# A change to a kernel

A Trainium2 kernel in raw Bass. Each change is traced through the code before it is run; then its result is given, and at the end why.

## The inputs

From the reference program:

~~~python
kernel_name = 'mk_adaln_d1_jaxref_r4_f8030c'
_drawn_inputs = setup_inputs
def setup_inputs(seed: int=0):
    np.random.seed(seed)
    _w = jnp.asarray
    def _L0_attn_setup():
        import jax, jax.numpy as jnp
        import numpy as np
        BATCH, SEQ, D_MODEL, D_STATE = (4, 1024, 512, 256)
        key = jax.random.key(seed)
        kx, kb, kc = jax.random.split(key, 3)
        x = jax.random.normal(kx, (BATCH, SEQ, D_MODEL), dtype=jnp.float32)
        B = jax.random.normal(kb, (D_STATE, D_MODEL), dtype=jnp.float32) * 0.01
        C = jax.random.normal(kc, (D_MODEL, D_STATE), dtype=jnp.float32) * 0.01
        D = jnp.zeros((D_MODEL,), dtype=jnp.float32)
        return {'x': x, 'B': B, 'C': C, 'D': D}
    _L0_attn_in = _L0_attn_setup()
    def _L0_ffn_setup():
        import jax, jax.numpy as jnp
        import numpy as np
        E = 8
        K = 2
        DIM = 512
        INTER = 352
        N_SHARED = 2
        STD = 0.02
        key = jax.random.key(seed)
        ks = jax.random.split(key, 9)
        B, S = (2, 512)
        return {'x': jax.random.normal(ks[0], (B, S, DIM), dtype=jnp.float32), 'gate_w': jax.random.normal(ks[1], (E, DIM), dtype=jnp.float32) * STD, 'router_bias': jnp.zeros((E,), dtype=jnp.float32), 'W1': jax.random.normal(ks[2], (E, DIM, INTER), dtype=jnp.float32) * STD, 'W3': jax.random.normal(ks[3], (E, DIM, INTER), dtype=jnp.float32) * STD, 'W2': jax.random.normal(ks[4], (E, INTER, DIM), dtype=jnp.float32) * STD, 'sw1': jax.random.normal(ks[5], (N_SHARED * INTER, DIM), dtype=jnp.float32) * STD, 'sw3': jax.random.normal(ks[6], (N_SHARED * INTER, DIM), dtype=jnp.float32) * STD, 'sw2': jax.random.normal(ks[7], (DIM, N_SHARED * INTER), dtype=jnp.float32) * STD}
    _L0_ffn_in = _L0_ffn_setup()
    _L0_c = _w((lambda *s: np.random.randn(*s).astype(np.float32) * 0.05)(1, 512))
    _L0_wmod = _w((lambda *s: np.random.randn(*s).astype(np.float32) * 0.05)(512, 6 * 512) * 512 ** (-0.5))
    _d = {'L0_attn_x': _L0_attn_in['x'], 'L0_attn_B': _L0_attn_in['B'], 'L0_attn_C': _L0_attn_in['C'], 'L0_attn_D': _L0_attn_in['D'], 'L0_ffn_gate_w': _L0_ffn_in['gate_w'], 'L0_ffn_router_bias': _L0_ffn_in['router_bias'], 'L0_ffn_W1': _L0_ffn_in['W1'], 'L0_ffn_W3': _L0_ffn_in['W3'], 'L0_ffn_W2': _L0_ffn_in['W2'], 'L0_ffn_sw1': _L0_ffn_in['sw1'], 'L0_ffn_sw3': _L0_ffn_in['sw3'], 'L0_ffn_sw2': _L0_ffn_in['sw2'], 'L0_c': _L0_c, 'L0_wmod': _L0_wmod}
    _x0 = _d['L0_attn_x']
    _d['L0_attn_x'] = jax.random.normal(jax.random.fold_in(jax.random.key(seed), 1), (1, 2048, 512), dtype=_x0.dtype)
    del _x0
    return _d
def setup_inputs(seed=0):
    import zlib
    import numpy as np
    out = dict(_drawn_inputs(seed))
    spreads = {'L0_attn_D': (0.0, 0.325), 'L0_ffn_router_bias': (0.0, 0.8)}
    factors = {'L0_attn_B': 6.532,
     'L0_attn_C': 6.521,
     'L0_ffn_gate_w': 8.0,
     'L0_ffn_W1': 7.96,
     'L0_ffn_W3': 7.806,
     'L0_ffn_W2': 7.794,
     'L0_ffn_sw1': 3.999,
     'L0_ffn_sw3': 3.911,
     'L0_ffn_sw2': 3.904}
    for name, (base, spread) in spreads.items():
        noise = np.random.default_rng([zlib.crc32(name.encode()), seed]).standard_normal(out[name].shape)
        drawn = base * np.exp(spread * noise) if base else spread * noise
        out[name] = jnp.asarray(drawn.astype(out[name].dtype))
    for name, factor in factors.items():
        out[name] = (out[name] * factor).astype(out[name].dtype)
    return out
~~~

## The kernel

This version passes the check below. Parts that the changes do not touch are left out, as marked.

~~~python
from contextlib import ExitStack
import concourse.bass as bass
from concourse import mybir
F32 = mybir.dt.float32
F32R = mybir.dt.float32r
BF16 = mybir.dt.bfloat16
I32 = mybir.dt.int32
U32 = mybir.dt.uint32
ALU = mybir.AluOpType
ACT = mybir.ActivationFunctionType
AX = mybir.AxisListType
P = 128
T, D, N, F, E = 2048, 512, 256, 352, 8
KD, KN = D // P, N // P
NT = T // P
NP = NT // 2
KF = -(-F // P)
FP = KF * P
UP = 2 * F
WSZ = KD * UP + KF * D
WDN = KD * UP
PIECES = [(0, WDN // 2), (WDN // 2, WDN), (WDN, WSZ)]
NW = len(PIECES)
SMAX = 2 * T // P + E
# ... lines 25 to 31 stand in the diff
EPS = 1e-5
BIG = 3.0e38
_sizes = [("ident", P), ("tri", P), ("ones", P), ("io", 2 * E), ("io8", 2 * E), ("eoff", E),
          ("steps", SMAX), ("thr", NT), ("even", SMAX // 2), ("jseq", E + 2), ("jseq0", E + 2),
          ("par", E + 4)]
COL, _at = {}, 0
for _n, _s in _sizes:
    COL[_n] = (_at, _at + _s)
    _at += _s
CW = _at
TB_ROW, TB_OFF = 0, SMAX
TB_NEED = TB_OFF + SMAX + 1
TB_ORDER = TB_NEED + SMAX + 1
# ... lines 45 to 50 left out
def build(nc, x, ccol, wmod, bt, ct, dvec, gwt, rb, w_all, consts, out):
# ... lines 52 to 54 left out
    with ExitStack() as ctx:
        def sb(name, shape, dt=F32):
            return ctx.enter_context(nc.sbuf_tensor(name, shape, dt))
        def sem(name):
            return ctx.enter_context(nc.semaphore(name))
        bank = [ctx.enter_context(nc.psum_tensor(f"bank{i}", [P, 512], F32)) for i in range(8)]
        cst = sb("cst", [P, CW])
        def const(name):
            return cst[:, COL[name][0]:COL[name][1]]
        ident = const("ident")
        tri_b = sb("tri_b", [P, P], BF16)
        ones_b = sb("ones_b", [P, P], BF16)
        x_all = sb("x_all", [P, NT, D])
# ... lines 68 to 88 left out
        thi = sb("thi", [P, KD, 2 * P], F32R)
        tlo = sb("tlo", [P, KD, 2 * P], F32R)
        st = sb("st", [P, KN, 2 * P])
        shi = sb("shi", [P, KN, 2 * P], F32R)
        slo = sb("slo", [P, KN, 2 * P], F32R)
        xtf = sb("xtf", [P, 2, D])
        bn1 = sb("bn1", [P, 2, 6])
        bn2 = sb("bn2", [P, 2, 6])
        mv1 = sb("mv1", [P, 2, 2])
        mv2 = sb("mv2", [P, 2, 2])
        ve1 = sb("ve1", [P, 2])
        ve2 = sb("ve2", [P, 2])
        rs1 = sb("rs1", [P, 2])
# ... lines 102 to 113 stand in the diff
        sw = sb("sw", [P, 2, NT])
        den = sb("den", [P, NT])
        wts = sb("wts", [P, NT, 2])
        pos = sb("pos", [P, NT, 2])
        nE = sb("nE", [P, E])
        idx = [[sb(f"idx{j}{k}", [P, 1], U32) for k in range(2)] for j in range(2)]
        tr = sb("tr", [1, SMAX])
        ev = sb("ev", [1, SMAX // 2])
        ti = sb("ti", [1, TBW], I32)
        tl = sb("tl", [P, E])
        cum = sb("cum", [P, E])
        base = sb("base", [P, E])
        ne = sb("ne", [1, E])
# ... lines 127 to 141 left out
        btr = xtf[:, :, :].rearrange("p b d -> p (b d)").rearrange("p (k n) -> p k n", k=KD)
# ... lines 143 to 145 left out
        ring = [x_all[:, NT // 2 + r * KD:NT // 2 + (r + 1) * KD, :] for r in range(2)] + [
# ... lines 147 to 176 left out
        s_tanh = sem("s_tanh")
# ... lines 178 to 191 left out
        s_rt = sem("s_rt")
# ... lines 193 to 209 left out
        def iterations(eng, body, first=0):
            for it in range(first, 5):
                body(it, it, it)
            with eng.Fori(5, NP) as it:
                body(it, 5, NP - 1)
            for it in range(NP, NP + 4):
# ... lines 216 to 230 left out
        def pairs_of_b(eng):
            return eng.value_load(ti[0:1, TB_ITERS:TB_ITERS + 1], min_val=NP - 2, max_val=SMAX // 2 - 2) + 2
        def is_last(lo):
            return int(lo == NP + 2)
        def live(lag, lo, hi):
            return lo - lag >= 0 and hi - lag < NP
        def routes(lo, hi):
            return lo - 4 >= 0 and hi - 4 < NP - 1
# ... lines 239 to 243 left out
        def steps(eng, iters, step):
# ... lines 245 to 253 left out
            with eng.Fori(2, NP - 1) as c:
                for j in range(2):
                    step(iters + c, j, c, False)
            for j in range(2):
                step(iters + (NP - 1), j, NP - 1, j == 1)
        @block.sync
        def _(sp):
# ... lines 261 to 275 left out
            sp.dma_start(dbc, dvec.to_broadcast([P, D])).then_inc(l_attn, 16)
# ... lines 277 to 284 left out
            sp.dma_start(rbias[:, :], rb.to_broadcast([P, E])).then_inc(l_gate, 16)
            sp.wait_ge(pchain, 3)
            sp.dma_start(ys[SMIN * P:, :].rearrange("(s p) d -> p s d", p=P),
                         zrow[:, :].unsqueeze(1).to_broadcast([P, SMAX - SMIN, D])).then_inc(s_pad, 16)
# ... lines 289 to 292 left out
            def body(it, lo, hi):
# ... lines 294 to 301 left out
                if is_last(lo):
                    sp.wait_ge(s_nat, NP * 16)
                    sp.wait_ge(s_xd, NP)
                    sp.dma_start(hrow[1], hs[(NP - 1) * 2 * P:NP * 2 * P, :].rearrange("(b p) d -> p b d", p=P)
# ... lines 306 to 319 left out
            sp.wait_ge(s_scat, 64 * NP)
# ... lines 321 to 323 left out
            sp.wait_ge(s_h2T, NP)
# ... lines 325 to 360 left out
            with sp.Fori(1, NP - 2) as c:
# ... lines 362 to 364 left out
            next_c(iters + (NP - 2), 0, NT - 1)
            store_out(NP - 3, 1)
            for c in (NP - 2, NP - 1):
                for j in range(2):
                    store_out(c, j)
            for j in range(2):
                sp.wait_ge(q["C", "ydma"][j], 16 * NP)
        @block.gpsimd
        def _(pool):
# ... lines 374 to 394 left out
            def with_d(it, lo, hi):
                if live(1, lo, hi):
# ... lines 397 to 400 left out
                    for j in range(2):
                        pool.tensor_tensor(tmpa[:, j, :], tbuf[:, j, :], a12[:, 0, :], ALU.mult).then_inc(s_xa, 1)
                    pool.wait_ge(s_xa, p * 2 + 2)
                    for j in range(2):
                        pool.tensor_tensor(tmpa[:, j, :], tmpa[:, j, :], a12[:, 1, :], ALU.add).then_inc(s_xb, 1)
                    pool.wait_ge(s_xb, p * 2 + 2)
                    xp = x_all[:, bass.ds(p * 2, 2), :]
                    pool.tensor_tensor(xp, xp, tmpa[:, :, :], ALU.add).then_inc(s_xd, 1)
            def body(it, lo, hi):
                if lo > 1:
                    with_d(it, lo, hi)
                if live(2, lo, hi):
                    p = it - 2
                    pool.wait_ge(s_st2, p * 2 + 2)
                    pool.tensor_tensor(ve2[:, :], mv2[:, :, 1], eps_t[:, :], ALU.add).then_inc(s_ve2, 1)
# ... lines 416 to 419 left out
                if live(0, lo, hi):
                    pool.wait_ge(s_st1, it * 2 + 2)
                    pool.tensor_tensor(ve1[:, :], mv1[:, :, 1], eps_t[:, :], ALU.add).then_inc(s_ve1, 1)
# ... lines 423 to 431 left out
                def scatter(p, last):
                    landed, known = 16 if last else value(pool, p * 16 + 16), value(pool, p * KR + KR)
                    pool.wait_ge(s_fold, 1)
                    pool.wait_ge(s_hrow[last], landed)
                    pool.wait_ge(s_rt, known)
                    for j in range(2):
                        for k in range(2):
                            pool.indirect_dma_start(
                                xs[:, :], bass.IndirectOffsetOnAxis(ap=idx4[last][:, 2 * j + k:2 * j + k + 1], axis=0),
                                hrow[last][:, j, :], None).then_inc(s_scat, 16)
                if is_last(lo):
                    scatter(it - 4, 0)
                    scatter(it - 3, 1)
                if routes(lo, hi) and not is_last(lo):
                    scatter(it - 4, 0)
                if lo in (NP, NP + 1):
                    low(1, WSZ, [[0, 1], [2]][lo - NP])
# ... lines 449 to 451 left out
            for n in range(KN):
                pool.tensor_tensor(cga[:, n, :], cga[:, n, :], mods[:, 2, :], ALU.mult).then_inc(s_cga, 1)
            pool.tensor_tensor(a12[:, 0, :], dbc, mods[:, 2, :], ALU.mult).then_inc(s_a12, 1)
            pool.wait_ge(s_a12, 1)
            pool.tensor_tensor(a12[:, 1, :], a12[:, 0, :], mods[:, 0, :], ALU.mult).then_inc(s_a12, 1)
            pool.wait_ge(s_a12, 2)
            pool.tensor_tensor(a12[:, 0, :], a12[:, 0, :], mods[:, 1, :], ALU.mult).then_inc(s_a12, 1)
# ... lines 459 to 464 left out
            pool.tensor_tensor(down_a, down_a, mods[:, 5, :].unsqueeze(1).to_broadcast([P, KF, D]),
                               ALU.mult).then_inc(s_w2g, 1)
# ... lines 467 to 474 left out
            fetch(table(TB_ORDER + 1, 0, E), 0, lambda: pool.wait_ge(q["A", "dn"], NT))
# ... lines 476 to 488 left out
            def gather(i, j, first):
# ... lines 490 to 494 left out
                for k, dst in ((0, tbuf), (1, xtf)):
# ... lines 496 to 500 left out
            with pool.Fori(1, NP) as i:
# ... lines 502 to 504 left out
        def _(act):
            def hidden(p, j, lo):
# ... lines 507 to 511 left out
                if not is_last(lo):
# ... lines 513 to 524 left out
            def body(it, lo, hi):
# ... lines 526 to 533 left out
                                       ACT.Copy).then_inc(s_thi, 1)
                    if lo == 1:
                        first_weights(0)
                        first_weights(1)
                if live(3, lo, hi):
                    p = it - 3
                    act.wait_ge(s_h2T, p + 1)
                    if lo > 3:
                        act.wait_ge(q["A", "up"], p * 2)
                    for j in range(2):
                        act.activation(xah[:, j, :], bank[4 + j][:, :], ACT.Copy).then_inc(q["A", "xhi"], 1)
                        if is_last(lo):
                            act.activation(xtf[:, j, :], bank[4 + j][:, :], ACT.Copy).then_inc(s_xtf, 1)
# ... lines 547 to 553 stand in the diff
                    hidden(p, 0, lo)
                if live(1, lo, hi):
                    p = it - 1
                    act.wait_ge(s_stp, p + 1)
                    if lo > 1:
                        act.wait_ge(s_slo, p)
                    else:
                        act.wait_ge(s_fold, 1)
                        act.wait_ge(s_a12, 1)
                    for n in range(KN):
                        act.activation(st[:, n, :], bank[6][:, n * 2 * P:(n + 1) * 2 * P], ACT.Tanh,
                                       bias=bsa[:, n:n + 1]).then_inc(s_tanh, 1)
                    act.wait_ge(s_tanh, p * 2 + 2)
# ... lines 567 to 569 left out
                if is_last(lo):
                    pad(act, E - PAD_ACT, E, s_pad_act)
                if live(3, lo, hi):
                    hidden(it - 3, 1, lo)
                    if not is_last(lo):
                        p = it - 3
                        act.wait_ge(s_lg, p * 2 + 2)
                        act.activation(sc[:, bass.ds(p * 2, 2), :], lg[:, bass.ds(p * 2, 2), :],
# ... lines 578 to 580 left out
            def modulation(i):
                m = WM[i]
                act.wait_ge(s_mod, i + 1)
                act.activation(mods[:, m, :], bank[i % 2][:, :], ACT.Identity,
                               bias=const("ones")[:, 0:1] if m in (1, 4) else zrow[:, 0:1]).then_inc(s_modc, 1)
# ... lines 586 to 619 left out
            act.wait_ge(s_stp, NP)
# ... lines 621 to 625 left out
        def _(pe):
            def product(dst, pairs):
                n = len(pairs)
                for m, (ah, al, bh, bl) in enumerate(pairs):
                    pe.matmul(dst, ah, bh, start=(m == 0), stop=False)
                    pe.matmul(dst, ah, bl, start=False, stop=False)
                    mm = pe.matmul(dst, al, bh, start=False, stop=(m == n - 1))
                return mm
            def modulation(i):
# ... lines 635 to 637 left out
                for k in range(KD):
                    mm = pe.matmul(bank[i % 2][:, :], silb[k], ring[i % 4][:, k, :],
                                   start=(k == 0), stop=(k == KD - 1))
                mm.then_inc(s_mod, 1)
# ... lines 642 to 645 left out
            for j in range(2):
                for k in range(KD):
                    mm = pe.transpose(bank[4 + j][:, k * P:(k + 1) * P], mods[:, j, k * P:(k + 1) * P], ident)
            mm.then_inc(s_colT, 1)
# ... lines 650 to 652 left out
            for n in range(KN):
                for k in range(KD):
                    mm = pe.matmul(bank[6][:, n:n + 1], btr[:, k, n * P:(n + 1) * P],
                                   cols[:, 0, k:k + 1], start=(k == 0), stop=(k == KD - 1))
            mm.then_inc(s_bsaT, 1)
            def transposes(dst, src):
                for k in range(KD):
                    mm = pe.transpose(dst[:, k * P:(k + 1) * P], src[:, k * P:(k + 1) * P], ident)
                return mm
            def up(sec, i, j, off, there=None):
                xh, xl = (xah, xal) if sec == "A" else (xbh, xbl)
                pe.wait_ge(q[sec, "xlo"], i * 2 + (j + 1))
                for m in range(KD):
# ... lines 666 to 668 left out
                    for h in range(2):
# ... lines 670 to 677 left out
                        mm = pe.matmul(dst, xl[:, j, a], wh, start=False, stop=(m == KD - 1))
                mm.then_inc(q[sec, "up"], 1)
            def down(sec, i, j, off, to, there=None):
# ... lines 681 to 683 left out
                for m in range(KF):
# ... lines 685 to 687 left out
                    dst = bank[to + j][:, :]
                    pe.matmul(dst, gth[:, a], wh, start=(m == 0), stop=False)
                    pe.matmul(dst, gth[:, a], wl, start=False, stop=False)
                    mm = pe.matmul(dst, gtl[:, a], wh, start=False, stop=(m == KF - 1))
                mm.then_inc(q[sec, "dn"], 1)
            def turn_g(dst):
                for m in range(KF):
                    mm = pe.transpose(dst[:, m * P:(m + 1) * P], gbuf[:, m * P:(m + 1) * P], ident)
                return mm
            def body(it, lo, hi):
                if live(1, lo, hi):
# ... lines 699 to 705 left out
                    for j in range(2):
                        mm = transposes(bank[2 + j], tbuf[:, j, :])
                    mm.then_inc(s_tT, 1)
                if live(3, lo, hi):
# ... lines 710 to 713 left out
                    for j in range(2):
                        mm = transposes(bank[4 + j], h2[:, j, :])
                    mm.then_inc(s_h2T, 1)
                if live(2, lo, hi):
                    p = it - 2
                    pe.wait_ge(s_slo, p + 1)
                    if lo > 2:
                        pe.wait_ge(s_x1, p * 2)
                    if lo == 3:
                        pe.wait_ge(s_modc, 6)
                    if lo > 3:
                        pe.wait_ge(q["A", "y"], (it - 4) * 2 + 1)
                    for j in range(2):
                        t = slice(j * P, (j + 1) * P)
                        mm = product(bank[j][:, :], [(shi[:, n, t], slo[:, n, t], chi[:, n, :], clo[:, n, :])
                                                     for n in range(KN)])
                    mm.then_inc(s_at, 1)
                def last_tile():
# ... lines 732 to 753 stand in the diff
                    if lo == hi == 3:
                        pe.wait_ge(w_ready, NW - 1)
                        pe.wait_ge(s_gwl, 1)
                    if live(1, lo, hi):
                        pe.wait_ge(s_tlo, (it - 1) * 2 + 2)
                    if lo > 3:
                        pe.wait_ge(q["A", "g"], (it - 3) * 2)
                        pe.wait_ge(s_lg, (it - 3) * 2)
                    up("A", it - 3, 0, 0)
                if live(2, lo, hi):
                    pe.wait_ge(s_x1, (it - 2) * 2 + 2)
# ... lines 765 to 771 stand in the diff
                    else:
                        pe.wait_ge(q["A", "xhi"], (it - 3) * 2 + 2)
                    pe.wait_ge(q["A", "g"], (it - 3) * 2 + 1)
                    turn_g(bank[4]).then_inc(q["A", "gt"], 1)
                if live(1, lo, hi):
                    p = it - 1
                    pe.wait_ge(s_thi, p * 2 + 2)
                    pe.wait_ge(s_tlo, p * 2 + 2)
                    if lo > 1:
                        pe.wait_ge(s_tanh, p * 2)
                    for n in range(KN):
                        t = slice(n * P, (n + 1) * P)
                        mm = product(bank[6][:, n * 2 * P:(n + 1) * 2 * P],
                                     [(bhi[:, k, t], blo[:, k, t], thi[:, k, :], tlo[:, k, :]) for k in range(KD)])
                    mm.then_inc(s_stp, 1)
                if live(3, lo, hi):
                    if not is_last(lo):
                        pe.wait_ge(s_lg, (it - 3) * 2 + 1)
                    up("A", it - 3, 1, 0)
                if live(3, lo, hi):
                    p = it - 3
                    if lo > 3:
                        pe.wait_ge(q["A", "y"], (it - 4) * 2 + 1)
                    if lo == hi == 3:
                        pe.wait_ge(w_ready, NW)
                    down("A", p, 0, 0, 0)
# ... lines 798 to 804 stand in the diff
            pe.wait_ge(s_foldc, 1)
            pe.wait_ge(s_modc, 5)
            pe.wait_ge(l_gate, 32)
            body(2, 2, 2)
            pe.wait_ge(s_x1, 2)
            modulation(5)
            iterations(pe, body, 3)
            def turn(i, j):
                pe.wait_ge(q["S", "xin"][j], i * 16 + 16)
                transposes(bank[j], xin[:, j, :]).then_inc(q["S", "xt"], 1)
            off_b = [pe.alloc_register(f"off_b{j}") for j in range(2)]
            need_up = [pe.alloc_register(f"need_up{k}") for k in range(2)]
# ... lines 817 to 823 left out
            def step(i, j, c, end):
                first, last = isinstance(i, int) and end, not isinstance(i, int) and end
                off = pe.snap(off_b[j], min_val=0, max_val=WSZ)
                if not last:
# ... lines 828 to 850 left out
            pe.wait_ge(q["A", "y"], NT)
            pe.wait_ge(q["A", "glo"], NT)
            pe.wait_ge(s_tlo, NT)
            pe.wait_ge(s_tanh, NT)
# ... lines 855 to 857 left out
            pe.wait_ge(q["C", "y"], NT - 2)
            down("S", iters + (NP - 1), 1, pe.snap(off_b[1], min_val=0, max_val=WSZ), 5)
        @block.vector
        def _(dve):
            count = [0]
            def link(ins, wait=True):
                count[0] += 1
                ins.then_inc(chain, 1)
                if wait:
                    dve.wait_ge(chain, count[0])
            dve.wait_ge(l_small, 32)
            link(dve.tensor_copy(tri_b[:, :], const("tri")))
            link(dve.tensor_copy(ones_b[:, :], const("ones")))
            dve.wait_ge(s_sil, 1)
            for k in range(KD):
                dve.tensor_scalar(silb[k], const("ones"), sil[:, k:k + 1], None, ALU.mult).then_inc(s_silb, 1)
            def guard(m, t, done):
                g, t1, t2 = mods[:, m, :], t[:, 0, :], t[:, 1, :]
                link(dve.tensor_scalar(t1, g, 0.0, 2.0, ALU.is_ge, ALU.mult))
# ... lines 877 to 883 stand in the diff
                if lo > 3 or j:
                    dve.wait_ge(q["A", "gt"], p * 2 + j)
                dve.tensor_tensor(gbuf[:, 0:F], s1[:, :], bank[3][:, 0:F], ALU.mult).then_inc(q["A", "g"], 1)
            def low_a(p, j, lo):
                dve.wait_ge(q["A", "ghi"], p * 2 + (j + 1))
                dve.tensor_tensor(gtl[:, :], bank[4 + j][:, 0:FP], gth[:, :].bitcast(F32),
                                  ALU.subtract).then_inc(q["A", "glo"], 1)
            def finish_a(p, j, lo):
                dve.wait_ge(q["A", "dn"], p * 2 + (j + 1))
                xt = x_all[:, bass.ds(p * 2 + j, 1), :].rearrange("p a d -> p (a d)")
                dve.tensor_tensor(xt, bank[j][:, :], xt, ALU.add).then_inc(q["A", "y"], 1)
# ... lines 895 to 902 stand in the diff
                        ins = dve.tensor_tensor(sel[:, :, :], sc[:, pair, :],
# ... lines 904 to 935 stand in the diff
                        ins = dve.tensor_scalar(rows_of_pair, pos[:, pair, :], 0.0, None, ALU.add)
                    ins.then_inc(s_rt, 1)
            r0 = slice(0, 1)
            S, J = SMAX, E + 2
            one = const("ones")[r0, 0:E]
            tl0 = tl[r0, :]
            total, last_n = cum[r0, E - 1:E], ordn[:, E - 1:E]
            steps_c = const("steps")[r0, :]
            def over(v, n):
                return v[r0, :].unsqueeze(1).to_broadcast([1, n, E])
            def per(c, n):
                return c.unsqueeze(2).to_broadcast([1, n, E])
# ... lines 948 to 950 left out
            nums = xtf[r0, 0, 0:S * E].rearrange("o (s e) -> o s e", e=E)
            done, used = (state[r0, S * E + n * J * E:S * E + (n + 1) * J * E].rearrange("o (s e) -> o s e", e=E)
                          for n in range(2))
            def table_rows():
                dve.wait_ge(s_rt, NP * KR)
                link(dve.tensor_tensor(nE[:, :], rbase[:, :], const("eoff"), ALU.subtract))
                b3 = big3[:, 0:E * NT].rearrange("p (e t) -> p e t", e=E)
                link(dve.tensor_tensor(b3, nE[:, :].unsqueeze(2).to_broadcast([P, E, NT]),
                                       const("thr").unsqueeze(1).to_broadcast([P, E, NT]), ALU.is_gt), False)
                dve.tensor_copy(ti[:, TB_N:TB_N + E], nE[r0, :]).then_inc(s_cnt, 1)
                dve.wait_ge(chain, count[0])
                link(dve.tensor_reduce(tl[:, :], b3, AX.X, ALU.add))
                link(dve.tensor_scalar(ne[:, :], tl0, 1.0, None, ALU.min), False)
                link(dve.tensor_tensor_scan(cum[:, :], const("ones")[:, 0:E], tl[:, :], 0.0, ALU.mult, ALU.add), False)
                link(dve.tensor_scalar(rmt[:, :], tl0, -float(P), float(R), ALU.mult, ALU.add))
                link(dve.tensor_copy(ne[:, 0:1], one[:, 0:1]), False)
                link(dve.tensor_tensor(ge, per(steps_c, S), over(cum, S), ALU.is_ge))
                link(dve.tensor_tensor_scan(ordn[:, :], one, ne[:, :], 0.0, ALU.mult, ALU.add), False)
                link(dve.tensor_tensor(rows, ge, over(rmt, S), ALU.mult), False)
                link(dve.tensor_tensor(nums, ge, over(ne, S), ALU.mult))
                link(dve.tensor_reduce(tr[:, :], rows, AX.X, ALU.add), False)
                link(dve.tensor_reduce(tq[:, 0:S], nums, AX.X, ALU.add), False)
                link(dve.tensor_copy(tq[:, S:S + 1], last_n))
                dve.scalar_tensor_tensor(ti[:, TB_ROW:TB_ROW + S], steps_c, float(P), tr[:, :],
                                         ALU.mult, ALU.add).then_inc(s_row, 1)
            def table_rest():
                link(dve.tensor_scalar(tqi[:, :], tq[:, :], 1.0, None, ALU.add), False)
                link(dve.tensor_scalar(ti[:, TB_NEED:TB_NEED + S], tq[:, 0:S], float(NW), float(NW),
                                       ALU.mult, ALU.add), False)
                link(dve.tensor_scalar(ti[:, TB_NEED + S:TB_NEED + S + 1], last_n, float(NW), float(NW),
                                       ALU.mult, ALU.add), False)
                link(dve.tensor_scalar(ev[:, :], const("even")[r0, :], total, None, ALU.is_lt))
                link(dve.tensor_scalar(tqi[:, :], tqi[:, :], 1, None, ALU.bitwise_and), False)
                link(dve.tensor_reduce(tr[:, 0:1], ev[:, :], AX.X, ALU.add), False)
                link(dve.tensor_tensor(done, over(ordn, J), per(const("jseq")[r0, :], J), ALU.is_lt), False)
                link(dve.tensor_tensor(used, over(ordn, J), per(const("jseq0")[r0, :], J), ALU.is_le))
                link(dve.tensor_scalar(ti[:, TB_OFF:TB_OFF + S + 1], tqi[:, :], float(WSZ), None, ALU.mult), False)
                link(dve.tensor_scalar(ti[:, TB_ITERS:TB_ITERS + 1], tr[:, 0:1], -2.0, None, ALU.add), False)
                link(dve.tensor_scalar(ti[:, TB_JEND:TB_JEND + 1], last_n, 2.0, None, ALU.add), False)
                link(dve.tensor_tensor(used, used, over(tl, J), ALU.mult))
                link(dve.tensor_reduce(tr[:, 1:1 + J], done, AX.X, ALU.add), False)
                link(dve.tensor_reduce(tr[:, 1 + J:1 + 2 * J], used, AX.X, ALU.add))
                dve.tensor_copy(ti[:, TB_ORDER:TB_ORDER + J], tr[:, 1:1 + J])
                dve.tensor_scalar(ti[:, TB_FIN:TB_FIN + J], tr[:, 1 + J:1 + 2 * J], 1.0, None,
                                  ALU.max).then_inc(s_tab, 1)
            def first_weights(k):
                dve.wait_ge(s_w0, k + 1)
                (low_, raw_), (high_, _) = of_slot_a(wlo, wlo_a, k), of_slot_a(whi, whi_a, k)
                dve.tensor_tensor(low_, raw_, high_.bitcast(F32), ALU.subtract).then_inc(w_ready, 1)
            def body(it, lo, hi):
# ... lines 1001 to 1006 stand in the diff
                    if lo > 1:
                        dve.wait_ge(s_stp, p)
                    for j in range(2):
                        t = slice(j * P, (j + 1) * P)
                        dve.tensor_tensor(tlo[:, :, t], bank[2 + j][:, :].rearrange("p (k m) -> p k m", k=KD),
                                          thi[:, :, t].bitcast(F32), ALU.subtract).then_inc(s_tlo, 1)
                if live(3, lo, hi):
                    p = it - 3
                    for j in range(2):
                        if is_last(lo):
                            dve.wait_ge(s_xtf, j + 1)
                        else:
# ... lines 1019 to 1021 left out
                if live(2, lo, hi):
# ... lines 1023 to 1025 left out
                    for j in range(2):
                        xt = x_all[:, bass.ds(p * 2 + j, 1), :].rearrange("p a d -> p (a d)")
                        dve.tensor_tensor(xt, bank[j][:, :], xt, ALU.add).then_inc(s_x1, 1)
# ... lines 1029 to 1039 left out
                    for j in range(2):
                        xt = x_all[:, bass.ds(p * 2 + j, 1), :].rearrange("p a d -> p (a d)")
                        dve.bn_stats(bn2[:, j, :], xt).then_inc(s_bn2, 1)
                if live(0, lo, hi):
                    done = value(dve, it * 2 + 2)
                    dve.wait_ge(l_small, 32)
                    dve.wait_ge(s_bn1, done)
                    for j in range(2):
                        dve.bn_aggr(mv1[:, j, :], bn1[:, j, :]).then_inc(s_st1, 1)
                if live(2, lo, hi):
                    done = value(dve, (it - 2) * 2 + 2)
                    dve.wait_ge(l_small, 32)
                    dve.wait_ge(s_bn2, done)
# ... lines 1053 to 1060 stand in the diff
                between(1)
                if live(2, lo, hi):
                    p = it - 2
                    dve.wait_ge(s_st2, p * 2 + 2)
                    if lo > 2:
                        dve.wait_ge(s_h2T, p)
                        dve.wait_ge(s_nat, p * 16)
                    for j in range(2):
                        xt = x_all[:, bass.ds(p * 2 + j, 1), :].rearrange("p a d -> p (a d)")
                        dve.scalar_tensor_tensor(h2[:, j, :], xt, mv2[:, j, 0:1], mods[:, 4, :],
                                                 ALU.subtract, ALU.mult).then_inc(s_u, 1)
                        between(2 + j)
                else:
                    between(2, 3)
                if live(4, lo, hi):
                    finish_a(it - 4, 1, lo)
                between(4)
                if live(2, lo, hi):
                    p = it - 2
                    dve.wait_ge(s_rs2, p + 1)
                    dve.wait_ge(s_u, p * 2 + 2)
                    for j in range(2):
                        dve.scalar_tensor_tensor(h2[:, j, :], h2[:, j, :], rs2[:, j:j + 1], mods[:, 3, :],
                                                 ALU.mult, ALU.add).then_inc(s_h2, 1)
                        between(5 + j)
                else:
# ... lines 1087 to 1093 stand in the diff
                        dve.wait_ge(s_tT, it)
                        dve.wait_ge(s_xa, it * 2)
                    for j in range(2):
# ... lines 1097 to 1105 stand in the diff
                if live(1, lo, hi):
                    p = it - 1
                    dve.wait_ge(s_shi, p + 1)
# ... lines 1109 to 1115 stand in the diff
                    first_weights(2)
                if live(3, lo, hi):
                    product_a(it - 3, 1, lo)
                if live(3, lo, hi):
# ... lines 1120 to 1126 stand in the diff
            link(dve.tensor_copy(rbase[:, :], const("eoff")))
            link(dve.tensor_copy(ti[:, TB_PAR:TB_PAR + E + 4], const("par")[0:1, :]))
            dve.wait_ge(s_colT, 1)
            for j in range(2):
                cv = bank[4 + j][:, :].rearrange("p (k m) -> p k m", k=KD)[:, :, 0]
                ins = dve.tensor_copy(cols[:, j, :], cv)
                ins.then_inc(s_cols, 1) if j == 0 else link(ins)
            dve.wait_ge(l_attn, 48)
            for k in range(KD):
                dve.tensor_scalar(bhi[:, k, :], btr[:, k, :], cols[:, 1, k:k + 1], None, ALU.mult).then_inc(s_bhi, 1)
            for k in range(KD):
                dve.wait_ge(s_bhi, k + 1)
                dve.scalar_tensor_tensor(blo[:, k, :], btr[:, k, :], cols[:, 1, k:k + 1],
                                         bhi[:, k, :].bitcast(F32), ALU.mult, ALU.subtract)
# ... lines 1141 to 1157 left out
            guard(5, xtf, s_gb)
            dve.wait_ge(s_gb, 1)
            link(dve.memset(gbuf[:, F:FP], 0.0))
            body(3, 3, 3)
            for g in range(2, 4):
                dve.wait_ge(l_x[g], 16)
            body(4, 4, 4)
            with dve.Fori(5, NP) as it:
                body(it, 5, NP - 1)
            for it in range(NP, NP + 4):
                body(it, it, it)
            def routed():
                ty = state[:, 0:NT * E].rearrange("p (t e) -> p t e", e=E)
                yp = state[:, NT * E:NT * E + NT]
                link(dve.tensor_tensor(base[:, :], cum[:, :], tl[:, :], ALU.subtract))
# ... lines 1173 to 1181 stand in the diff
                link(dve.tensor_tensor(den[:, :], sw[:, 0, :], sw[:, 1, :], ALU.add))
                link(dve.tensor_scalar(den[:, :], den[:, :], 1e-12, None, ALU.max))
                link(dve.reciprocal(den[:, :], den[:, :]))
                for k in range(2):
                    link(dve.tensor_tensor(wts[:, :, k], sw[:, k, :], den[:, :], ALU.mult))
            def lows(i, j):
                dve.wait_ge(q["S", "xhi"], i * 2 + (j + 1))
                dve.tensor_tensor(xbl[:, j, :], bank[j][:, :], xbh[:, j, :].bitcast(F32),
                                  ALU.subtract).then_inc(q["S", "xlo"], 1)
            def offsets(c, j, first):
                if not first:
                    dve.wait_ge(s_gath[j], c * 32)
                for k in range(2):
                    dve.tensor_copy(idx[j][k][:, :], pos[:, bass.ds(c * 2 + j, 1), k]).then_inc(q["C", "idx"], 1)
            def finish(i, c, j):
# ... lines 1197 to 1205 left out
                dve.scalar_tensor_tensor(y, tbuf[:, j, :], w[0], bank[5 + j][:, :],
                                         ALU.mult, ALU.add).then_inc(q["C", "y"], 1)
                dve.wait_ge(q["C", "y"], n)
                dve.scalar_tensor_tensor(y, xtf[:, j, :], w[1], y, ALU.mult, ALU.add).then_inc(s_c2, 1)
                dve.wait_ge(s_c2, n)
                dve.tensor_tensor(y, y, mods[:, 5, :], ALU.mult).then_inc(s_c3, 1)
                dve.wait_ge(s_c3, n)
                dve.tensor_tensor(y, y, xt, ALU.add).then_inc(s_c4, 1)
            def step(i, j, c, end):
                first, last = isinstance(i, int) and end, not isinstance(i, int) and end
                if not last:
# ... lines 1217 to 1223 left out
                dve.tensor_tensor(gbuf[:, 0:F], s1[:, :], bank[3][:, 0:F], ALU.mult).then_inc(q["S", "g"], 1)
# ... lines 1225 to 1229 left out
                if c is not None and not (isinstance(c, int) and c + j == 0):
                    finish(i - 1 + j, c - 1 + j, 1 - j)
                    if not last:
                        offsets(c + j, 1 - j, False)
            dve.wait_ge(s_stp, NP)
# ... lines 1235 to 1240 left out
            dve.wait_ge(q["A", "y"], NT)
            steps(dve, iters, step)
            finish(iters + (NP - 1), NP - 1, 1)
def kernel(L0_attn_x, L0_attn_B, L0_attn_C, L0_attn_D, L0_ffn_gate_w, L0_ffn_router_bias, L0_ffn_W1,
# ... lines 1245 to 1263 left out
    const = np.zeros((P, CW), f)
    def put(name, v):
        const[:, COL[name][0]:COL[name][1]] = v
# ... lines 1267 to 1269 left out
    put("io", np.tile(np.arange(E), 2))
    put("io8", np.tile(np.arange(E) + E, 2))
    put("eoff", np.arange(E) * R)
    put("steps", np.arange(SMAX))
    put("thr", np.arange(NT) * P)
# ... lines 1275 to 1278 left out
    arrays = {
# ... lines 1280 to 1288 left out
        "consts": const,
# ... lines 1290 to 1298 left out
~~~

## The check

Each version is built for the chip and then run in the instruction-level simulator with its race detector on. The run must end, and the outputs must be finite and agree with the reference within bounds. A version can fail by a data race, a semaphore race, a deadlock, NaN or inf, wrong values, a read of memory that it has not written, or a refusal by the build. The simulator fills memory that was never written with NaN and refuses most reads of bytes that still belong to an earlier tile. The race detector takes semaphore waits and drains, with what follows from them, as order. Queue order serves between TensorE's matmuls and transposes, except in the row-tile case below; on another engine it does not order a compute instruction's write after an earlier compute instruction's read, whatever the distance. It also counts as data races, when nothing orders them, two engines on one PSUM bank and 32-partition quadrant, reads included; two matmuls from different row tiles of one tiling mode into one bank and quadrant; and two Pool instructions in which different Q7 cores both read or both write the same 16 partitions, the cores being counted from each operand's start partition. A wait on an engine's compute instruction covers its earlier compute instructions. Most reads of SBUF or PSUM bytes last written under another tensor's name are refused, padding included.

## Change 1, to the kernel above

~~~diff
--- before.py
+++ after.py
@@ -25,7 +25,7 @@
 SMIN = 2 * T // P
 R = T + P
 PAD_ACT = 3
-KR = 20
+KR, KM, KB = 12, 6, 9
 UPA = UP + E
 SH = KD * E
 SHARED_A, SHARED_B = E + 1, E
@@ -102,12 +102,13 @@
         rs2 = sb("rs2", [P, 2])
         sc = sb("sc", [P, NT, E])
         lg = sb("lg", [P, NT, E])
-        oh = [sb("oh1", [P, NT, E]), sb("oh2", [P, NT, E])]
+        oh = sb("oh", [P, NT, 2, E])
         sel = sb("sel", [P, 2, E])
-        ra = sb("ra", [P, 2, E])
+        ahead = sb("ahead", [P, 2, E, 2 * E])
+        lower = sb("lower", [P, E, E])
+        rank = sb("rank", [P, 2, E])
+        ra = sb("ra", [P, 2, 2, E])
         rc = sb("rc", [P, 2, E])
-        rm = sb("rm", [P, 2])
-        ri = sb("ri", [P, 2])
         mask = sb("mask", [P, 2, E], BF16)
         rbase = sb("rbase", [P, E])
         idx4 = [sb(f"idx4{b}", [P, 4], U32) for b in range(2)]
@@ -547,7 +548,7 @@
                     if is_last(lo):
                         act.wait_ge(s_gate, 1)
                         act.activation(sc[:, bass.ds(p * 2, 2), :],
-                                       bank[7][:, 0:2 * E].rearrange("p (b e) -> p b e", b=2),
+                                       bank[6][:, 0:2 * E].rearrange("p (b e) -> p b e", b=2),
                                        ACT.Sigmoid).then_inc(s_sc, 1)
                     if lo == 3:
                         first_weights(2)
@@ -732,22 +733,22 @@
                     if lo > 4:
                         pe.wait_ge(q["A", "y"], (it - 4) * 2)
                     down("A", it - 4, 1, 0, 0)
-                def ranks(p):
-                    pe.wait_ge(s_rt, p * KR + 13)
+                def ranks(p, to):
+                    pe.wait_ge(s_rt, p * KR + KM)
                     at_, all_ = 2 * E, 4 * E
-                    pe.matmul(bank[7][:, at_:at_ + 2 * E], tri_b[:, :], mask[:, :, :], start=True, stop=False)
-                    pe.matmul(bank[7][:, at_ + E:at_ + 2 * E], ones_b[:, :], mask[:, 0, :], start=False, stop=True)
-                    pe.matmul(bank[7][:, all_:all_ + E], ones_b[:, :], mask[:, 0, :], start=True, stop=False)
-                    pe.matmul(bank[7][:, all_:all_ + E], ones_b[:, :], mask[:, 1, :],
+                    pe.matmul(to[:, at_:at_ + 2 * E], tri_b[:, :], mask[:, :, :], start=True, stop=False)
+                    pe.matmul(to[:, at_ + E:at_ + 2 * E], ones_b[:, :], mask[:, 0, :], start=False, stop=True)
+                    pe.matmul(to[:, all_:all_ + E], ones_b[:, :], mask[:, 0, :], start=True, stop=False)
+                    pe.matmul(to[:, all_:all_ + E], ones_b[:, :], mask[:, 1, :],
                               start=False, stop=True).then_inc(s_rank, 1)
                 if is_last(lo):
                     last_tile()
-                    ranks(it - 4)
+                    ranks(it - 4, bank[7])
                     pe.wait_ge(s_xtf, 2)
-                    pe.wait_ge(s_rt, (it - 4) * KR + 15)
+                    pe.wait_ge(s_tanh, NP * 2)
                     for j in range(2):
                         for k in range(KD):
-                            mm = pe.matmul(bank[7][:, j * E:(j + 1) * E], xtf[:, j, k * P:(k + 1) * P],
+                            mm = pe.matmul(bank[6][:, j * E:(j + 1) * E], xtf[:, j, k * P:(k + 1) * P],
                                            gw[:, k, :], start=(k == 0), stop=(k == KD - 1))
                     mm.then_inc(s_gate, 1)
                 if live(3, lo, hi):
@@ -765,7 +766,7 @@
                 if live(4, lo, hi) and not is_last(lo):
                     last_tile()
                 if is_last(lo):
-                    ranks(it - 3)
+                    ranks(it - 3, bank[6])
                 if live(3, lo, hi):
                     if is_last(lo):
                         pe.wait_ge(s_xtf, 2)
@@ -798,7 +799,7 @@
                     pe.wait_ge(q["A", "g"], p * 2 + 2)
                     turn_g(bank[5]).then_inc(q["A", "gt"], 1)
                 if routes(lo, hi) and not is_last(lo):
-                    ranks(it - 4)
+                    ranks(it - 4, bank[7])
             pe.wait_ge(s_fold, 1)
             body(1, 1, 1)
             modulation(4)
@@ -877,7 +878,10 @@
                 link(dve.scalar_tensor_tensor(t2, g, -1.0, g, ALU.mult, ALU.max))
                 link(dve.tensor_scalar(t2, t2, 0.25, None, ALU.max))
                 dve.scalar_tensor_tensor(g, t1, -1.0, t2, ALU.add, ALU.mult).then_inc(done, 1)
-            io, io8 = (const(n).rearrange("p (t e) -> p t e", e=E) for n in ("io", "io8"))
+            first8 = const("io")[:, 0:E]
+            which2 = const("io")[:, 0:2].unsqueeze(1).unsqueeze(3).to_broadcast([P, 2, 2, E])
+            link(dve.tensor_tensor(lower[:, :, :], first8.unsqueeze(1).to_broadcast([P, E, E]),
+                                   first8.unsqueeze(2).to_broadcast([P, E, E]), ALU.is_lt))
             def product_a(p, j, lo):
                 n = p * 2 + (j + 1)
                 dve.wait_ge(q["A", "silu"], n)
@@ -895,8 +899,8 @@
             def route(p, lo, *which):
                 last = isinstance(p, int) and p == NP - 1
                 pair = bass.ds(p * 2, 2)
-                def of_both(t):
-                    return t[:, :].unsqueeze(2).to_broadcast([P, 2, E])
+                others = sel[:, :, :].unsqueeze(2).to_broadcast([P, 2, E, E])
+                own = sel[:, :, :].unsqueeze(3).to_broadcast([P, 2, E, E])
                 for n in which:
                     if n == 0:
                         dve.wait_ge(s_sc, p + 1)
@@ -904,32 +908,32 @@
                                                 rbias[:, :].unsqueeze(1).to_broadcast([P, 2, E]), ALU.add)
                     else:
                         dve.wait_ge(s_rt, p * KR + n)
-                    if n in (1, 7):
-                        ins = dve.tensor_reduce(rm[:, :], sel[:, :, :], AX.X, ALU.max)
-                    if n in (2, 8):
-                        ins = dve.tensor_tensor(ra[:, :, :], sel[:, :, :], of_both(rm), ALU.is_equal)
-                    if n in (3, 9):
-                        ins = dve.scalar_tensor_tensor(rc[:, :, :], ra[:, :, :], -float(E), io8, ALU.mult, ALU.add)
-                    if n in (4, 10):
-                        ins = dve.tensor_reduce(ri[:, :], rc[:, :, :], AX.X, ALU.min)
-                    if n in (5, 11):
-                        ins = dve.tensor_tensor(oh[n // 11][:, pair, :], io, of_both(ri), ALU.is_equal)
+                    if n == 1:
+                        ins = dve.tensor_tensor(ahead[:, :, :, E:2 * E], others, own, ALU.is_equal)
+                    if n == 2:
+                        ins = dve.tensor_tensor(ahead[:, :, :, 0:E], others, own, ALU.is_gt)
+                    if n == 3:
+                        ins = dve.tensor_tensor(ahead[:, :, :, E:2 * E], ahead[:, :, :, E:2 * E],
+                                                lower[:, :, :].unsqueeze(1).to_broadcast([P, 2, E, E]), ALU.mult)
+                    if n == 4:
+                        ins = dve.tensor_reduce(rank[:, :, :], ahead[:, :, :, :], AX.X, ALU.add)
+                    if n == 5:
+                        ins = dve.tensor_scalar(mask[:, :, :], rank[:, :, :], 2.0, None, ALU.is_lt)
                     if n == 6:
-                        ins = dve.scalar_tensor_tensor(sel[:, :, :], oh[0][:, pair, :], -BIG, sel[:, :, :],
-                                                       ALU.mult, ALU.add)
-                    if n == 12:
-                        ins = dve.tensor_tensor(mask[:, :, :], oh[0][:, pair, :], oh[1][:, pair, :], ALU.add)
-                    if n == 13:
+                        ins = dve.tensor_tensor(oh[:, pair, :, :], rank[:, :, :].unsqueeze(2).to_broadcast([P, 2, 2, E]),
+                                                which2, ALU.is_equal)
+                    if n == 7:
                         dve.wait_ge(s_rank, p + 1)
-                        ins = dve.tensor_tensor(rc[:, :, :], bank[7][:, 2 * E:4 * E].rearrange("p (t e) -> p t e", e=E),
+                        ins = dve.tensor_tensor(rc[:, :, :], bank[6 if last else 7][:, 2 * E:4 * E].rearrange("p (t e) -> p t e", e=E),
                                                 rbase[:, :].unsqueeze(1).to_broadcast([P, 2, E]), ALU.add)
-                    if n == 14:
-                        ins = dve.tensor_tensor(rbase[:, :], bank[7][:, 4 * E:5 * E], rbase[:, :], ALU.add)
-                    if n in (15, 17):
-                        ins = dve.tensor_tensor(ra[:, :, :], rc[:, :, :], oh[(n - 15) // 2][:, pair, :], ALU.mult)
-                    if n in (16, 18):
-                        ins = dve.tensor_reduce(pos[:, pair, (n - 16) // 2], ra[:, :, :], AX.X, ALU.add)
-                    if n == 19:
+                    if n == 8:
+                        ins = dve.tensor_tensor(rbase[:, :], bank[6 if last else 7][:, 4 * E:5 * E], rbase[:, :], ALU.add)
+                    if n == 9:
+                        ins = dve.tensor_tensor(ra[:, :, :, :], rc[:, :, :].unsqueeze(2).to_broadcast([P, 2, 2, E]),
+                                                oh[:, pair, :, :], ALU.mult)
+                    if n == 10:
+                        ins = dve.tensor_reduce(pos[:, pair, :], ra[:, :, :, :], AX.X, ALU.add)
+                    if n == 11:
                         if lo > 4 and not last:
                             dve.wait_ge(s_scat, p * 64)
                         rows_of_pair = idx4[last][:, :].rearrange("p (t k) -> p t k", k=2)
@@ -1001,6 +1005,8 @@
                 def between(*which):
                     if routes(lo, hi) and not is_last(lo):
                         route(it - 4, lo, *which)
+                if is_last(lo):
+                    route(it - 4, lo, *range(KM + 1))
                 if live(1, lo, hi):
                     p = it - 1
                     dve.wait_ge(s_thi, p * 2 + 2)
@@ -1053,8 +1059,8 @@
                     for j in range(2):
                         dve.bn_aggr(mv2[:, j, :], bn2[:, j, :]).then_inc(s_st2, 1)
                 if is_last(lo):
-                    route(it - 4, lo, *range(KR))
-                    route(it - 3, lo, *range(13))
+                    route(it - 4, lo, *range(KM + 1, KR))
+                    route(it - 3, lo, *range(KM + 1))
                 between(0)
                 if live(3, lo, hi):
                     product_a(it - 3, 0, lo)
@@ -1087,7 +1093,6 @@
                     between(5, 6)
                 if live(3, lo, hi) and not is_last(lo):
                     low_a(it - 3, 0, lo)
-                between(7, 8)
                 if live(0, lo, hi):
                     dve.wait_ge(s_rs1, it + 1)
                     if lo > 0:
@@ -1097,9 +1102,6 @@
                         xt = x_all[:, bass.ds(it * 2 + j, 1), :].rearrange("p a d -> p (a d)")
                         dve.tensor_scalar(tbuf[:, j, :], xt, mv1[:, j, 0:1], rs1[:, j:j + 1],
                                           ALU.subtract, ALU.mult).then_inc(s_t, 1)
-                        between(9 + 2 * j, 10 + 2 * j)
-                else:
-                    between(9, 10, 11, 12)
                 if lo == 1:
                     first_weights(0)
                     first_weights(1)
@@ -1109,7 +1111,7 @@
                     dve.tensor_tensor(slo[:, :, :], st[:, :, :], shi[:, :, :].bitcast(F32),
                                       ALU.subtract).then_inc(s_slo, 1)
                 if is_last(lo):
-                    route(it - 3, lo, *range(13, KR))
+                    route(it - 3, lo, *range(KM + 1, KR))
                     low_a(it - 3, 0, lo)
                     table_rows()
                 if lo == 3:
@@ -1120,7 +1122,7 @@
                     finish_a(it - 3, 0, lo)
                 if live(3, lo, hi):
                     low_a(it - 3, 1, lo)
-                between(*range(13, KR))
+                between(*range(KM + 1, KR))
                 if is_last(lo):
                     table_rest()
             body(0, 0, 0)
@@ -1173,9 +1175,9 @@
                 link(dve.scalar_tensor_tensor(base[:, :], base[:, :], float(P), const("eoff"),
                                               ALU.mult, ALU.subtract))
                 for k in range(2):
-                    link(dve.tensor_tensor(ty, oh[k][:, :, :], sc[:, :, :], ALU.mult))
+                    link(dve.tensor_tensor(ty, oh[:, :, k, :], sc[:, :, :], ALU.mult))
                     link(dve.tensor_reduce(sw[:, k, :], ty, AX.X, ALU.add))
-                    link(dve.tensor_tensor(ty, oh[k][:, :, :], base[:, :].unsqueeze(1).to_broadcast([P, NT, E]),
+                    link(dve.tensor_tensor(ty, oh[:, :, k, :], base[:, :].unsqueeze(1).to_broadcast([P, NT, E]),
                                            ALU.mult))
                     link(dve.tensor_reduce(yp, ty, AX.X, ALU.add))
                     link(dve.tensor_tensor(pos[:, :, k], pos[:, :, k], yp, ALU.add))
~~~

### Trace

1. Hunks in order.
 - Constants: `KR` 20→12, new `KM = 6`, `KB = 9` (no printed use).
 - Buffers: `oh` becomes one `[P, NT, 2, E]`; `ahead`, `lower`, `rank` are new; `ra` grows; `rm`, `ri` go.
 - ACT: the last sigmoid reads bank 6 instead of bank 7.
 - PE: `ranks(p, to)` waits `p * KR + KM`. The last gate product writes bank 6 behind `s_tanh`, and the wait on step 15 goes. `ranks(it - 3, bank[6])`; the others keep bank 7.
 - DVE setup: `lower` is built with `link`; `io`/`io8` views go.
 - `route`: 12 new steps.
 - `body`: for the last pass, steps 0..6 of pair 6 move to the head, then 7..11, then pair 7; the `between(7..12)` calls go and the tail is `range(KM + 1, KR)`.
 - `routed`: `oh[:, :, k, :]`.

2. Is each step issued once per pair? A regular pass calls `between(0)`, `between(1)`, 2 and 3 (inside `live(2)` or in its else), `between(4)`, 5 and 6 (same form), then `between(*range(KM + 1, KR))` = 7..11. That is 12 increments of `s_rt`, equal to `KR`. At it = 4 the pair is 0 and `s_rt` ends at 12; at it = 9 the pair is 5 and it ends at 72. At it = 10, `routes` is true (6 < 7) but `between` is barred by `is_last`; pair 6 gets 0..6 and 7..11, pair 7 gets 0..6 and 7..11, ending at 96 = `NP * KR`, which `table_rows` waits for. At it = 11, `routes` asks 7 < 7 and is false. The counts agree.

3. Is the arithmetic a correct top-2? `others[e,f]` = sel[f], `own[e,f]` = sel[e]. Step 2 gives sel[f] > sel[e]; step 1 gives equality, and step 3 multiplies by `lower`, which is `f < e` since `unsqueeze(1)` yields f and `unsqueeze(2)` yields e. Step 4 sums 2E entries, so `rank` is a permutation of 0..7 with ties to the lower index. The old code took the smallest index among maxima too. `mask` is rank < 2. `which2` comes from `np.tile(np.arange(E), 2)` columns 0..1, so values 0 and 1 along the k axis. `oh[..., k, :]` is rank == k. Steps 9 and 10 form rc·oh summed over E into `pos[:, pair, :]`, shape [P,2,2]. Right values.

4. Are the operands legal? The widest patterns, [P,2,E,E], [P,2,2,E] and [P,2,E,2E], have three free dims, the 3-D form of the tensor_tensor layout or the 4-D tensor layout of the Trainium skill (SBUF page). All start at partition 0, so two SBUF inputs share a quadrant. Steps 7 and 8 take one PSUM and one SBUF input. Only 0/1 values go into the BF16 `mask`, by compare, not by accumulation.

5. Same-engine hazards on DVE, where queue order is not enough. Step n waits `p * KR + n`, so it follows completion of steps 0..n-1.
 - `sel`: step 0 of p+1 overwrites it; its readers are 1 and 2, and step 3 of p already waited past both.
 - `ahead`: step 1 of p+1 waits (p+1)·12+1, past step 4 of p. Steps 1 and 2 write disjoint halves; step 3 waits for both.
 - `rank`: readers 5 and 6; step 7 waited past them.
 - `rc` (read by 9), `ra` (read by 10), `rbase` (read by 7 and written by 8) all have a later step's wait between.
 - `mask`: PE reads it; step 7 of p waits `s_rank` p+1 before step 5 of p+1 can be issued.
 No unordered pair remains there.

6. Does PE read a ready `mask`? `ranks` waits p·12+6. Increments 1..6 are steps 0..5, and step 5 writes `mask`. For p = 6 that is 78, for p = 7 it is 90. Closed by `pe.wait_ge(s_rt, p * KR + KM)`.

7. Bank 7 in regular passes: could `ranks` now start early enough to meet another reader? Its program place is unchanged, after `pe.wait_ge(q["A", "g"], p * 2 + 2)`. The old threshold belonged to DVE steps issued before `product_a(it - 3, 1, lo)`, which is what that g wait covers, so the lower threshold gives up no order. Against step 8 of the previous pair: `s_rt` at p·12+6 includes all of pair p-1.

8. Last pass, bank 7. The removed wait on step 15 kept the gate product off bank 7 while DVE read ranks. The gate now writes bank 6, so bank 7 holds only ranks(6), read by steps 7 and 8 of pair 6. Does `up("A", 7, 0)` write bank 7? Its destination lines are left out. In the old code the same call followed the gate product with no printed wait for the sigmoid's read of bank 7, and the logits path is skipped for the last pair (`if not is_last(lo)` around the `s_lg` wait), so nothing printed points at that bank.

9. Last pass, bank 6. Earlier tenant: `s` products read by Tanh, two per pair, the last for pair 7 in pass 8. `pe.wait_ge(s_tanh, NP * 2)` = 16 covers every read. The gate product then signals `s_gate`, and ACT reads `bank[6][:, 0:2 * E]`. ranks(7) writes bank 6: is that behind ACT's read? Step 0 of pair 7 waits `s_sc` 8, which only that sigmoid reaches (pairs 0..6 supply 7); step 5 follows, then PE's wait for 90. Ordered. Its `start=True` clears bits of a finished group only. DVE reads bank 6 in steps 7 and 8 after `s_rank` 8. Next tenant: `down("S", ..., 5)` puts j = 1 in bank 6; PE first waits `q["A","y"]` NT, whose last increment is `finish_a(7, 1)` in pass 11, after those reads. The selector `6 if last else 7` matches: p = 7 is an int there, and Fori pairs are not ints and use bank 7.

10. Can the moved head wait stall? `route(6, 0..6)` at the head of DVE pass 10 waits `s_sc` 7, raised by ACT at the end of its pass 9 after `s_lg` 14. That needs PE's `up("A", 6, 1)` and other work of passes up to 9 only. PE pass 10 then does the h2 transposes and `down(6, 1)` (`low_a(6, 1)` ran in DVE pass 9), ranks(6) at 78, then the gate. DVE meanwhile waits `s_xtf`, which ACT raises before waiting `s_gate`. Steps 7..11 of pair 6 need `s_rank` 7, met; step 11 needs `s_scat` 384, pairs 0..5, issued by Pool pass 9. Pair 7 step 0 needs the sigmoid, which needs only the gate. ranks(7) comes after `up("A", 7, 0)`, and DVE reaches its `s_rank` 8 wait after `product_a(7, 0)`. No cycle.

11. Initial reads. `lower` is written from `const("io")` after `dve.wait_ge(l_small, 32)`, and `link` waits for it. `ahead` is filled in both halves before step 4. `oh` is filled for pairs 0..7 before `routed`. The additional `link` shifts `chain` by one; every printed wait on it is on `count[0]`.

12. Space: 1024 + 256 + 64 + 64 − 16 bytes of growth, `oh` unchanged; the total cannot be formed from the printed lines. Names `rm`, `ri`, `io` have no printed use left.

13. Weighing: no printed line gives a failure. The riskiest new access is ranks(7) into bank 6 behind ACT's sigmoid read, closed by `dve.wait_ge(s_sc, p + 1)` with `pe.wait_ge(s_rt, p * KR + KM)`. What stays open is the unseen space total and the unseen bank of the logits. The forecast is a pass.

Verdict before the run: it passes the check (chance of passing: 87 in 100).

### Result

The version passed the check. It also gave the right result on a Trainium2 chip.

## Why change 1 passed

A near version deadlocked:

~~~text
DeadlockException: Deadlock detected!
simulate(): machine quiescent with 19 timeline(s) still parked — deadlock:
  Core 0: DVE waits for an instruction of its own.
  The program has branches, so an instruction said to be still to come may never run.
  Core 0: DVE is stuck at I-5645 (TensorTens
~~~

From that version to this one:

~~~diff
--- before.py
+++ after.py
@@ -744,4 +744,5 @@
                 if is_last(lo):
                     last_tile()
+                    ranks(it - 4, bank[7])
                     pe.wait_ge(s_xtf, 2)
                     pe.wait_ge(s_tanh, NP * 2)
@@ -751,5 +752,4 @@
                                            gw[:, k, :], start=(k == 0), stop=(k == KD - 1))
                     mm.then_inc(s_gate, 1)
-                    ranks(it - 4, bank[7])
                 if live(3, lo, hi):
                     if lo == hi == 3:
@@ -1006,4 +1006,6 @@
                     if routes(lo, hi) and not is_last(lo):
                         route(it - 4, lo, *which)
+                if is_last(lo):
+                    route(it - 4, lo, *range(KM + 1))
                 if live(1, lo, hi):
                     p = it - 1
@@ -1058,7 +1060,6 @@
                         dve.bn_aggr(mv2[:, j, :], bn2[:, j, :]).then_inc(s_st2, 1)
                 if is_last(lo):
-                    route(it - 4, lo, *range(KM + 1))
+                    route(it - 4, lo, *range(KM + 1, KR))
                     route(it - 3, lo, *range(KM + 1))
-                    route(it - 4, lo, *range(KM + 1, KR))
                 between(0)
                 if live(3, lo, hi):
~~~

The place easiest to break is the order of `route` calls on DVE in the last pass. Both pairs count on one semaphore: `dve.wait_ge(s_rt, p * KR + n)` assumes that every step of every earlier pair has already been counted. With `KR` 12, step 1 of pair 7 waits for 85.

On entry `s_rt` is 72. `route(it - 4, lo, *range(KM + 1))` at the head adds 7, giving 79. `route(it - 4, lo, *range(KM + 1, KR))` adds 5, giving 84. Step 0 of pair 7, which waits on `s_sc` alone, makes it 85, so step 1 passes.

The near version issued `route(it - 3, lo, *range(KM + 1))` before pair 6's steps 7 to 11. After step 0 of pair 7 the count stood at 80. Step 1 needed 85, and the five missing increments came from DVE's own later instructions. The message agrees: "DVE waits for an instruction of its own", stuck at a TensorTensor. It is cut off, so that this is step 1, the `is_equal` into `ahead`, is likely rather than stated.

The deciding rule comes from the code: the threshold formula together with issue order. Putting pair 6's steps 7 to 11 first is what removes the stall. That swap alone, without the moves of `ranks` and of steps 0 to 6, was not run.

The trace in hindsight. The forecast was right. Step 2 carries the deciding fact: it lists pair 6 as 0..6 and 7..11 before pair 7, ending at 96. Step 10 follows the last pass across the engines and finds no cycle. Neither sets pair 7's step 1 threshold, 85, against the running count, which is the exact margin the near version missed, and step 13 names bank 6 as the riskiest access instead. Step 8 rested on the left-out destination of `up`, and step 12 left the space total open; the result settles both for this version, since it built and passed with the race detector on, and it was right on the chip.

To carry over. When steps of two work items share one counting semaphore with thresholds of the form `p * KR + n`, check in any reordering of the calls that all of item p's increments are issued before the first such wait of item p+1 on the same engine. Compare the running count at that wait, as a correct final total does not show it.
